# A change to a kernel

A Trainium2 kernel in raw Bass. Each change is traced through the code before it is run; then its result is given, and at the end why.

## The inputs

From the reference program:

~~~python
kernel_name = 'mk_prb_d1_jaxref_r8_4a0a99'
_drawn_inputs = setup_inputs
def setup_inputs(seed: int=0):
    np.random.seed(seed)
    _w = jnp.asarray
    def _L0_attn_setup():
        import jax, jax.numpy as jnp
        import numpy as np
        import math
        B, T, D = (4, 512, 128)
        H, DK, DV, C = (8, 128, 128, 64)
        def _rms_norm(x, eps=1e-06):
            return x * jax.lax.rsqrt(jnp.mean(x * x, axis=-1, keepdims=True) + eps)
        key = jax.random.key(seed)
        ks = jax.random.split(key, 7)
        s = 0.02
        return {'x': jax.random.normal(ks[0], (B, T, D), jnp.float32), 'Wq': jax.random.normal(ks[1], (H * DK, D), jnp.float32) * s, 'Wk': jax.random.normal(ks[2], (H * DK, D), jnp.float32) * s, 'Wv': jax.random.normal(ks[3], (H * DV, D), jnp.float32) * s, 'Wg': jax.random.normal(ks[4], (H, D), jnp.float32) * s, 'bg': jnp.full((H,), 3.0, jnp.float32), 'Wo': jax.random.normal(ks[5], (D, H * DV), jnp.float32) * s, 'qk_gain': jnp.asarray(4.0, jnp.float32)}
    _L0_attn_in = _L0_attn_setup()
    def _L0_ffn_setup():
        import jax, jax.numpy as jnp
        import numpy as np
        N, T, D = (4, 512, 128)
        NUM_EXPERTS = 8
        EXPERT_CAP = 2.0
        MLP_RATIO = 4
        HIDDEN = MLP_RATIO * D
        key = jax.random.key(seed)
        k1, k2, k3, k4 = jax.random.split(key, 4)
        x = jax.random.normal(k1, (N, T, D), dtype=jnp.float32)
        gate_w = jax.random.truncated_normal(k2, -2.0, 2.0, (D, NUM_EXPERTS), dtype=jnp.float32) * 0.02
        w1 = jax.random.normal(k3, (NUM_EXPERTS, D, HIDDEN), dtype=jnp.float32) * 0.02
        w2 = jax.random.normal(k4, (NUM_EXPERTS, HIDDEN, D), dtype=jnp.float32) * 0.02
        return {'x': x, 'gate_w': gate_w, 'w1': w1, 'w2': w2}
    _L0_ffn_in = _L0_ffn_setup()
    _d = {'L0_attn_x': _L0_attn_in['x'], 'L0_attn_Wq': _L0_attn_in['Wq'], 'L0_attn_Wk': _L0_attn_in['Wk'], 'L0_attn_Wv': _L0_attn_in['Wv'], 'L0_attn_Wg': _L0_attn_in['Wg'], 'L0_attn_bg': _L0_attn_in['bg'], 'L0_attn_Wo': _L0_attn_in['Wo'], 'L0_attn_qk_gain': _L0_attn_in['qk_gain'], 'L0_ffn_gate_w': _L0_ffn_in['gate_w'], 'L0_ffn_w1': _L0_ffn_in['w1'], 'L0_ffn_w2': _L0_ffn_in['w2']}
    _x0 = _d['L0_attn_x']
    _d['L0_attn_x'] = jax.random.normal(jax.random.fold_in(jax.random.key(seed), 1), (8, 256, 128), dtype=_x0.dtype)
    del _x0
    return _d
def setup_inputs(seed=0):
    import zlib
    import numpy as np
    out = dict(_drawn_inputs(seed))
    spreads = {'L0_attn_bg': (3.0, 0.6)}
    factors = {'L0_attn_Wg': 35.011, 'L0_ffn_gate_w': 8.0, 'L0_ffn_w1': 8.0, 'L0_ffn_w2': 8.0}
    for name, (base, spread) in spreads.items():
        noise = np.random.default_rng([zlib.crc32(name.encode()), seed]).standard_normal(out[name].shape)
        drawn = base * np.exp(spread * noise) if base else spread * noise
        out[name] = jnp.asarray(drawn.astype(out[name].dtype))
    for name, factor in factors.items():
        out[name] = (out[name] * factor).astype(out[name].dtype)
    return out
~~~

## The kernel

This version passes the check below. Parts that the changes do not touch are left out, as marked.

~~~python
import math
import concourse.bass as bass
from concourse import mybir
from contextlib import ExitStack
def norm_attention_and_expert_choice_ffn_kernel(
    nc: bass.Bass,
    x: bass.AP,
    Wq: bass.AP,
    Wk: bass.AP,
    Wv: bass.AP,
    Wg: bass.AP,
    bg: bass.AP,
    Wo: bass.AP,
    qk_gain: bass.AP,
    gate_w: bass.AP,
    w1: bass.AP,
    w2: bass.AP,
    out: bass.AP,
):
    fp32 = mybir.dt.float32
    fp32r = mybir.dt.float32r
    fp16 = mybir.dt.float16
# ... lines 23 to 25 left out
    ALU = mybir.AluOpType
    ACT = mybir.ActivationFunctionType
    AX = mybir.AxisListType
    ds = bass.ds
    P = 128
    B, T, D = x.shape
    HT = T // P
    NT = B * HT
    H = Wg.shape[0]
    C = 64
    G = 4
    GW = G * P
    E = gate_w.shape[1]
    F = w1.shape[2]
    FT = F // P
    K = 2 * T // E
    BP = B * K // P
    TOPS = 8
    LN_EPS, RMS_EPS = 1e-5, 1e-6
    NEG = -1.0e30
    TINY = 1.0e-15
    UNIT = 2.0 * P
    assert D == P and HT == 2 and T == 4 * C and H == 2 * G and 2 * K == P and B * E == 64 and E == H
    def bc(ap, *shape):
        return ap.broadcast_to(list(shape))
    ctx = ExitStack()
    with ctx:
        def sb(name, shape, dt=fp32):
            return ctx.enter_context(nc.sbuf_tensor(name, shape, dt))
        def sem(name):
            return ctx.enter_context(nc.semaphore(name))
        def sems(name, n):
            return [sem(f"{name}{i}") for i in range(n)]
        bank = [ctx.enter_context(nc.psum_tensor(f"bank{i}", [P, 512], fp32)) for i in range(8)]
        x_in = sb("x_in", [P, NT, D])
        xn_h = sb("xn_h", [P, NT, D], fp16)
        xn_l = sb("xn_l", [P, NT, D], fp16)
        decay = sb("decay", [P, B, H, 2])
        score_c = sb("score_c", [P, 1])
        cross_c = sb("cross_c", [P, 1])
        causal_b = sb("causal_b", [P, G * HT, C], bf16)
        ident = sb("ident", [P, P])
        ident_b = sb("ident_b", [P, P], bf16)
        slot_gate = sb("slot_gate", [P, E, BP])
        slot_tok = sb("slot_tok", [P, E, BP])
        tok_spread = sb("tok_spread", [B * E, E * K], fp16)
        pick_b = sb("pick_b", [B * E, B, P], fp16)
        tok_col = sb("tok_col", [P, HT])
        tok_row = sb("tok_row", [P, HT * T])
        w1_in = sb("w1_in", [P, E, F])
        w2_in = sb("w2_in", [P, E * FT, D])
        place = w1_in[:, :, :].rearrange("p e f -> p (e f)")
        xT = place[:, 0:NT * P]
        wv_in = place[:, NT * P:NT * P + H * D].rearrange("p (h d) -> p h d", h=H)
        wo_T = place[:, NT * P + H * D:NT * P + 2 * H * D].rearrange("p (h d) -> p h d", h=H)
        xn = sb("xn", [P, NT, D])
        gates_w = sb("gates_w", [P, H + E])
        bg_in = sb("bg_in", [P, H])
        later = sb("later", [P, P])
        whole = sb("whole", [P, P])
        w1_hl = [sb(f"w1_hl{i}", [P, 2, F], fp32r) for i in range(2)]
        w1h_s = sems("w1_hi", 2)
        w1l_s = sems("w1_lo", 2)
        xT_all = sb("xT_all", [P, B, 2, T], fp32r)
        proj_w = sb("proj_w", [P, 3, 2, H * P], fp32r)
        left = sb("left", [B * E, T])
        emask = sb("emask", [B * E, E])
        bmask = sb("bmask", [B * E, B])
        row_i = sb("row_i", [P, HT * T], i32)
        col_i = sb("col_i", [P, HT], i32)
        NSLOT = B * K
        picked = [xT_all[:, :, :, :].rearrange("p b c t -> p (b c t)")[:, 0:E * NSLOT],
                  proj_w[:, :, :, :].rearrange("p w c n -> p (w c n)")[:, 0:E * NSLOT]]
        picked = [part.rearrange("p (e s) -> p e s", e=E) for part in picked]
        with ExitStack() as c1:
            def sb1(name, shape, dt=fp32):
                return c1.enter_context(nc.sbuf_tensor(name, shape, dt))
            def sem1(name):
                return c1.enter_context(nc.semaphore(name))
            wq_in = sb1("wq_in", [P, H, D])
            wk_in = sb1("wk_in", [P, H, D])
            wo_in = sb1("wo_in", [P, H * P])
            gain_in = sb1("gain_in", [P, 1])
            sign = sb1("sign", [P, 1])
            gain_abs = sb1("gain_abs", [P, 1])
            causal = sb1("causal", [P, C])
            stats = sb1("stats", [P, NT, 6])
            mv = sb1("mv", [P, NT, 2])
            var = sb1("var", [P, NT])
            lnv = sb1("lnv", [P, NT])
            rs = sb1("rs", [P, NT])
            nw = sb1("nw", [P, NT])
            rstd = sb1("rstd", [P, NT])
            shift = sb1("shift", [P, NT])
            load_x = [sem1(f"load_x{m}") for m in range(4)]
            load_q, load_k, load_o, load_v = [sem1(f"load_w{c}") for c in "qkov"]
            load_s = sem1("load_s")
            load_g = sem1("load_gain")
            made = sem1("made")
            d = sem1("dve1")
            a = sem1("act1")
            pe_s = sem1("pe1")
            dve_at, act_at, pe_at = {}, {}, {}
            DVE_TILES = 11
            block = c1.enter_context(nc.Block())
            for n, name in enumerate(["q0", "q1", "k0", "k1", "xT0", "xT1", "xT2", "xT3", "woT0", "woT1"]):
                pe_at[name] = n + 1
            for n, name in enumerate(["ln_v", "rs", "q0", "q1"] + [f"xn{t}" for t in range(DVE_TILES, NT)] +
                                     ["k0", "k1", "xT0", "xTh0", "xT1", "xT2", "woT0"]):
                act_at[name] = n + 1
            steps = ["zero"]
            for m in range(5):
                steps += [f"st{t}" for t in range(4 * m, min(4 * m + 4, NT))]
                steps += [f"mv{t}" for t in range(max(4 * m - 4, 0), 4 * m)]
            steps += ["var", "sign0", "sign", "gain_abs", "cross_c", "score_c0", "score_c", "nw1", "nw2", "nw3", "rstd", "shift"]
            steps += [f"xn{t}" for t in range(DVE_TILES)]
            steps += ["q0", "q1", "k0", "k1", "xT3", "xTl0", "woT1"]
            for n, name in enumerate(steps):
                dve_at[name] = n + 1
            @block.sync
            def _(sp):
                x_v = x.rearrange("b (h p) d -> p (b h) d", p=P)
                for m in range(4):
                    sp.dma_start(x_in[:, 4 * m:4 * m + 4, :], x_v[:, 4 * m:4 * m + 4, :]).then_inc(load_x[m], 16)
                sp.dma_start(wq_in[:, :, :], Wq.rearrange("(h p) d -> p h d", p=P)).then_inc(load_q, 16)
                sp.dma_start(wk_in[:, :, :], Wk.rearrange("(h p) d -> p h d", p=P)).then_inc(load_k, 16)
                sp.dma_start(wo_in[:, :], Wo).then_inc(load_o, 16)
                sp.dma_start(wv_in[:, :, :], Wv.rearrange("(h p) d -> p h d", p=P)).then_inc(load_v, 16)
                for loaded in (*load_x, load_q, load_k, load_o, load_v):
                    sp.wait_ge(loaded, 16)
                sp.wait_ge(load_g, 16)
                sp.wait_ge(load_s, 48)
            @block.gpsimd
            def _(pool):
                n = 0
                def done(ins):
                    nonlocal n
                    n += 1
                    ins.then_inc(made, 1)
                    pool.wait_ge(made, n)
                done(pool.memset(ident[:, :], 0.0))
                done(pool.affine_select(out=ident[:, :], in_=ident[:, :], compare_op=ALU.not_equal, fill=1.0, base=0,
                                        pattern=[[-1, P]], channel_multiplier=1))
                done(pool.iota(row_i[:, :], pattern=[[1, HT * T]], base=0, channel_multiplier=0))
                done(pool.iota(col_i[:, :], pattern=[[P, HT]], base=0, channel_multiplier=1))
                done(pool.memset(later[:, :], 0.0))
                done(pool.memset(whole[:, :], 0.0))
                done(pool.memset(later[C:P, 0:C], 1.0))
                done(pool.memset(whole[0:C, :], 1.0))
                done(pool.memset(causal[:, :], 0.0))
                for c in range(2):
                    rows = causal[c * C:(c + 1) * C, :]
                    done(pool.affine_select(out=rows, in_=rows, compare_op=ALU.is_ge, fill=NEG, base=0,
                                            pattern=[[-1, C]], channel_multiplier=1))
                done(pool.tensor_copy(ident_b[:, :], ident[:, :]))
                done(pool.tensor_copy(causal_b[:, :, :], bc(causal[:, :].unsqueeze(1), P, G * HT, C)))
                assert n == 13
            @block.scalar
            def _(act):
                act.preload_act_table_set("natural_log_exp_and_others")
                act.dma_start(gain_in[:, :], qk_gain.partition_broadcast(P)).then_inc(load_g, 16)
                act.dma_start(gates_w[:, H:H + E], gate_w).then_inc(load_s, 16)
                act.dma_start(gates_w[:, 0:H], Wg.rearrange("h d -> d h"), allow_slow_non_contiguous=True)\
                   .then_inc(load_s, 16)
                act.dma_start(bg_in[:, :], bg.partition_broadcast(P)).then_inc(load_s, 16)
                n = 0
                def done(name, ins):
                    nonlocal n
                    n += 1
                    assert act_at[name] == n, name
                    ins.then_inc(a, 1)
                act.wait_ge(d, dve_at["var"])
                done("ln_v", act.activation(lnv[:, :], var[:, :], ACT.Ln))
                act.wait_ge(a, act_at["ln_v"])
                done("rs", act.activation(rs[:, :], lnv[:, :], ACT.Exp, scale=-0.5))
                def weight_hi(w, j):
                    name = f"{'qk'[w]}{j}"
                    act.wait_ge(pe_s, pe_at[name])
                    dst = proj_w[:, w, 0, j * GW:(j + 1) * GW]
                    if w:
                        done(name, act.activation(dst, bank[2 + 2 * w + j][:, :], ACT.Copy))
                    else:
                        act.wait_ge(d, dve_at["sign"])
                        done(name, act.activation(dst, bank[2 + 2 * w + j][:, :], ACT.Copy, scale=sign[:, 0:1]))
                weight_hi(0, 0)
                weight_hi(0, 1)
                act.wait_ge(d, dve_at["shift"])
                for t in range(DVE_TILES, NT):
                    done(f"xn{t}", act.activation(xn[:, t, :], x_in[:, t, :], ACT.Identity, scale=rstd[:, t:t + 1],
                                                  bias=shift[:, t:t + 1]))
                weight_hi(1, 0)
                weight_hi(1, 1)
                for m in range(3):
                    act.wait_ge(pe_s, pe_at[f"xT{m}"])
                    src = bank[(6 + m) % 8]
                    done(f"xT{m}", act.activation(xT[:, m * 512:(m + 1) * 512], src[:, :], ACT.Copy))
                    if m == 0:
                        done("xTh0", act.activation(xT_all[:, 0:2, 0, :], src[:, :].rearrange("p (b t) -> p b t", b=2),
                                                    ACT.Copy))
                act.wait_ge(pe_s, pe_at["woT0"])
                done("woT0", act.activation(wo_T[:, 0:G, :].rearrange("p h d -> p (h d)"), bank[6][:, :], ACT.Copy))
            @block.tensor
            def _(pe):
                n = 0
                def done(name, ins):
                    nonlocal n
                    n += 1
                    assert pe_at[name] == n, name
                    ins.then_inc(pe_s, 1)
                pe.wait_ge(made, 2)
                for w, (name, w_in, loaded) in enumerate((("q", wq_in, load_q), ("k", wk_in, load_k))):
                    pe.wait_ge(loaded, 16)
                    for j in range(2):
                        for h in range(G):
                            mm = pe.transpose(bank[2 + 2 * w + j][:, h * P:(h + 1) * P], w_in[:, G * j + h, :],
                                              ident[:, :])
                        done(f"{name}{j}", mm)
                for m in range(4):
                    pe.wait_ge(d, dve_at[f"xn{min(4 * m + 3, DVE_TILES - 1)}"])
                    if 4 * m + 3 >= DVE_TILES:
                        pe.wait_ge(a, act_at[f"xn{4 * m + 3}"])
                    for t in range(4):
                        mm = pe.transpose(bank[(6 + m) % 8][:, t * P:(t + 1) * P], xn[:, 4 * m + t, :], ident[:, :])
                    done(f"xT{m}", mm)
                pe.wait_ge(load_o, 16)
                for j in range(2):
                    pe.wait_ge(a, act_at[("xTh0", "xT1")[j]])
                    for h in range(G):
                        mm = pe.transpose(bank[6 + j][:, h * P:(h + 1) * P], wo_in[:, (G * j + h) * P:(G * j + h + 1) * P],
                                          ident[:, :])
                    done(f"woT{j}", mm)
            @block.vector
            def _(dve):
                n = 0
                def done(name, ins):
                    nonlocal n
                    n += 1
                    assert dve_at[name] == n, (name, n)
                    ins.then_inc(d, 1)
                def after(name):
                    dve.wait_ge(d, dve_at[name])
# ... lines 267 to 318 left out
                done("xT3", dve.tensor_copy(xT[:, 3 * 512:], bank[1][:, :]))
                dve.wait_ge(a, act_at["xTh0"])
                done("xTl0", dve.tensor_tensor(xT_all[:, 0:2, 1, :], xT[:, 0:512].rearrange("p (b t) -> p b t", b=2),
                                               xT_all[:, 0:2, 0, :].bitcast(fp32), ALU.subtract))
                dve.wait_ge(pe_s, pe_at["woT1"])
                done("woT1", dve.tensor_copy(wo_T[:, G:2 * G, :].rearrange("p h d -> p (h d)"), bank[7][:, :]))
                assert n == len(steps)
        NB = 4
        FIND = 8
        with ExitStack() as c2:
            def sb2(name, shape, dt=fp32):
                return c2.enter_context(nc.sbuf_tensor(name, shape, dt))
            def sem2(name):
                return c2.enter_context(nc.semaphore(name))
            def sems2(name, n):
                return [sem2(f"{name}{i}") for i in range(n)]
            onehot = [sb2(f"onehot{i}", [P, HT, E * K], fp16) for i in range(2)]
            tok_bc = [sb2(f"tok_bc{i}", [P, E * K], fp16) for i in range(2)]
            xs = sb2("xs", [P, 2, T], fp32r)
            z = sb2("z", [P, NT, H])
            za = sb2("za", [P, NT, H])
            zn = sb2("zn", [P, NT, H])
            logg = sb2("logg", [P, NT, H])
            gmax = sb2("gmax", [P, NT])
            gsh = sb2("gsh", [P, NT, E])
            gsum = sb2("gsum", [P, NT])
            ginv = sb2("ginv", [P, NT])
            probs = sb2("probs", [P, HT, B, E])
            top = sb2("top", [B * E, 2, K])
            top_i = sb2("top_i", [B * E, K], u32)
            best = sb2("best", [B * E, TOPS])
            best_i = sb2("best_i", [B * E, TOPS], u32)
            held = sb2("held", [B * E, 2])
            left_next = sb2("left_next", [B * E, T])
            top_t = sb2("top_t", [B * E, 2, K])
            qk = [sb2(f"qk{i}", [P, NB, GW]) for i in range(2)]
            junk = sb2("junk", [P, NB, G, P], bf16)
            ssq = [sb2(f"ssq{i}", [P, NB * G]) for i in range(2)]
            ms = sb2("ms", [P, NB * G])
            eps_c = sb2("eps_c", [P, NB * G])
            three_c = sb2("three_c", [P, NB * G])
            lms = sb2("lms", [P, NB * G])
            r0 = sb2("r0", [P, NB * G])
            nt = sb2("nt", [P, NB * G])
            vS = [sb2(f"vS{i}", [P, HT, GW]) for i in range(2)]
            qT = [sb2(f"qT{i}", [P, 2, G, T], fp16) for i in range(2)]
            kT = [sb2(f"kT{i}", [P, 2, G, T], fp16) for i in range(2)]
            sc = sb2("sc", [P, G * HT, C])
            ex = sb2("ex", [P, G * HT, C])
            smax = sb2("smax", [P, G * HT])
            ssum = sb2("ssum", [P, G * HT])
            sinv = sb2("sinv", [P, G * HT])
            AT = sb2("AT", [P, G, 3, P])
            s_zero = sem2("s_zero")
            split_s = sem2("tokens_split")
            xs_loaded = sem2("xs_loaded")
            experts_s = sem2("experts_loaded")
            pj = sems2("projected", 6)
            sq = sems2("squared", NB)
            raw = sems2("raw_copied", NB)
            vcp = sems2("v_copied", 2)
            mean = sems2("mean_sq", 2)
            lnm = sems2("ln_mean", 2)
            rsq = sems2("rsqrt", 2)
            newt = sem2("newton")
            nrm = sems2("normalised", 2)
            tr = sems2("transposed", NB)
            hi_s = sems2("hi_copied", NB)
            lo_s = sems2("lo_copied", NB)
            cross_s = sems2("cross_scores", 2)
            diag_s = sem2("chunk_scores")
            maxed = sem2("maxed")
            shifted = sem2("shifted")
            exped = sem2("exped")
            summed = sem2("summed")
            inverted = sem2("inverted")
            attn_s = sem2("attn_ready")
            ta = sem2("attn_turned")
            at_s = sem2("attn_T_copied")
            crossed = sems2("cross_weights", 2)
            av = sem2("weighted_values")
            summed_out = sem2("residual_added")
            topk = sem2("topk")
            rows_s = sem2("token_rows")
            early_pe = sem2("early_pe")
            early_act = sem2("early_act")
            masks_s = sem2("masks_made")
            early_dve = sem2("early_dve")
            pe_n = {name: n + 1 for n, name in enumerate(["logits", "n0", "n1", "decay", "probsT"])}
            act_n = {name: n + 1 for n, name in enumerate(["zexp", "zln", "gexp", "n0", "n1", "decay2", "decay3"])}
            dve_n = {name: n + 1 for n, name in enumerate(["z", "zn", "za", "gmax", "gsh", "logg", "gsum", "ginv",
                                                           "probs", "n0", "n1", "decay", "left"])}
            slots = sem2("slots_turned")
            asked = sem2("tokens_spread")
            spread = sem2("tokens_copied")
            hot = sem2("onehots")
            gath = sem2("gathered")
            gath_h = sem2("gathered_hi")
            gath_l = sem2("gathered_lo")
            PJB = [bank[0], bank[1], bank[6]]
            TRB = [bank[2], bank[3]]
            DB, XB, OB = bank[4], bank[5], bank[7]
            block = c2.enter_context(nc.Block())
            @block.sync
            def _(sp):
                src = xT_all[:, :, :, :].bitcast(fp32).rearrange("p b c t -> p b (c t)")
                dst = xs[:, :, :].bitcast(fp32).rearrange("p c t -> p (c t)")
                sp.wait_ge(split_s, 2)
                sp.dma_start(dst, src[:, 2, :]).then_inc(xs_loaded, 16)
                sp.wait_ge(early_pe, pe_n["n1"])
                sp.wait_ge(split_s, 6)
                sp.dma_start(w1_in[:, :, :], w1.rearrange("e d f -> d e f")).then_inc(experts_s, 16)
                sp.dma_start(w2_in[:, :, :], w2.rearrange("e (f p) d -> p (e f) d", p=P)).then_inc(experts_s, 16)
                with sp.Fori(3, B) as b:
                    sp.wait_ge(pj[5], 2 * b)
                    sp.dma_start(dst, src[:, ds(b, 1), :].rearrange("p o t -> p (o t)")).then_inc(xs_loaded, 16)
                sp.wait_ge(xs_loaded, 16 * (B - 2))
                sp.wait_ge(experts_s, 32)
            @block.tensor
            def _(pe):
# ... lines 439 to 464 left out
                PARTS = ((1, 0), (0, 1), (0, 0))
# ... lines 466 to 506 left out
                def values(b, g, h, fresh=False):
# ... lines 508 to 514 left out
                    for n, (blk, src, dst) in enumerate(((0, 0, 0), (2, 0, 1), (1, 1, 1))):
                        mm = pe.matmul(OB[:, dst * D:(dst + 1) * D], AT[:, h, blk, :],
                                       vS[g][:, src, h * P:(h + 1) * P], start=(g == 0 and h == 0 and n == 0),
                                       stop=(g == 1 and h == G - 1 and n > 0), skip_group_check=True)
# ... lines 519 to 536 left out
                def step(b, g, last=False, fresh=False):
                    nb, ng = (b, 1) if g == 0 else (b + 1, 0)
                    pb, pg = (b, 0) if g == 1 else (b - 1, 1)
                    if not last:
                        project(nb, ng, 0)
                    turn(b, g, 1)
                    if not last:
                        project(nb, ng, 1)
                        project(nb, ng, 2)
                    turn(b, g, 2)
                    turn_attn(pb, pg)
                    turn(b, g, 3)
                    if not last:
                        project(nb, ng, 3)
                        project(nb, ng, 4)
                    for h in range(G):
                        values(pb, pg, h, fresh)
                    if last:
                        pe.wait_ge(topk, FIND * (K // TOPS) + 3)
                        ask(0, 0, first=True)
                        ask(0, 1, first=True)
                    else:
                        project(nb, ng, 5)
                    cross(b, g, 0)
                    chunk(b, g)
                    if not last:
                        turn(nb, ng, 0)
                    cross(b, g, 1)
                def router_logits():
                    for t in range(NT):
                        mm = pe.matmul(DB[:, t * (H + E):(t + 1) * (H + E)], xT[:, t * P:(t + 1) * P], gates_w[:, :],
                                       start=True, stop=True)
                    mm.then_inc(early_pe, 1)
# ... lines 570 to 575 left out
                def log_decays():
                    pe.wait_ge(early_dve, dve_n["logg"])
                    by_tile = logg[:, :, :].rearrange("p (b t) h -> p t b h", t=HT)
                    BH = B * H
# ... lines 580 to 619 left out
                step(1, 0)
                with pe.Fori(1, B - 1) as j:
                    step(j, 1)
                    step(j + 1, 0)
# ... lines 624 to 637 left out
                for h in range(G):
                    values(B - 1, 1, h)
                with pe.Fori(2, B // 2 - 1) as j:
                    for k in range(2):
                        ask(j + 1, k)
# ... lines 643 to 646 left out
            def _(act):
# ... lines 648 to 657 left out
                def rsqrt(b, g, t):
                    u = 2 * b + g
                    cols = slice(t * 2 * G, (t + 1) * 2 * G)
                    act.wait_ge(mean[t], u + 1)
                    act.activation(lms[:, cols], ms[:, cols], ACT.Ln, scale=1.0 / P).then_inc(lnm[t], 1)
                    act.wait_ge(lnm[t], u + 1)
                    act.activation(r0[:, cols], lms[:, cols], ACT.Exp, scale=-0.5).then_inc(rsq[t], 1)
                def hi(b, g, k):
                    dst = (qT, kT)[k % 2][g][:, 0, :, (k // 2) * P:(k // 2 + 1) * P]
                    act.wait_ge(tr[k], 2 * b + g + 1)
                    act.activation(dst, TRB[k % 2][:, :].rearrange("p (h t) -> p h t", h=G), ACT.Copy)\
                       .then_inc(hi_s[k], 1)
                def value(b, g, t, fresh=False):
                    u = 2 * b + g
                    act.wait_ge(pj[NB + t], u + 1)
                    if not fresh:
                        act.wait_ge(av, u - 1)
                    act.activation(vS[g][:, t, :], PJB[1 + t][:, :], ACT.Copy).then_inc(vcp[t], 1)
                def exps(b, g):
                    act.wait_ge(shifted, 2 * b + g + 1)
                    act.activation(ex[:, :, :], sc[:, :, :], ACT.Exp, scale=score_c[:, 0:1]).then_inc(exped, 1)
                def attn_T(b, g):
                    act.wait_ge(ta, 2 * b + g + 1)
                    for t in range(HT):
                        for c in range(2):
                            rows = slice(c * C, (c + 1) * C)
                            ins = act.activation(AT[rows, :, t, rows],
                                                 DB[t * C:(t + 1) * C, :].rearrange("p (h c) -> p h c", h=G)[:, :, rows],
                                                 ACT.Copy)
                    ins.then_inc(at_s, 1)
# ... lines 688 to 697 left out
                def step(b, g, last=False, fresh=False):
                    nb, ng = (b, 1) if g == 0 else (b + 1, 0)
                    pb, pg = (b, 0) if g == 1 else (b - 1, 1)
                    hi(b, g, 0)
                    exps(pb, pg)
                    if not last:
                        square(nb, ng, 0)
                    hi(b, g, 1)
                    if not last:
                        square(nb, ng, 1)
                    attn_T(pb, pg)
                    if not last:
                        rsqrt(nb, ng, 0)
                    hi(b, g, 2)
                    hi(b, g, 3)
                    if last:
                        copy_tokens(0, 0, first=True)
                        copy_tokens(0, 1, first=True)
                    else:
                        square(nb, ng, 2)
                        square(nb, ng, 3)
                        value(nb, ng, 0, fresh)
                        rsqrt(nb, ng, 1)
                        value(nb, ng, 1, fresh)
                def router_exps():
                    act.wait_ge(early_dve, dve_n["za"])
                    act.activation(za[:, :, :], za[:, :, :], ACT.Exp, scale=-1.0).then_inc(early_act, 1)
                    act.wait_ge(early_act, act_n["zexp"])
                    act.activation(za[:, :, :], za[:, :, :], ACT.Ln, bias=1.0).then_inc(early_act, 1)
                    act.wait_ge(early_dve, dve_n["gsh"])
                    act.activation(gsh[:, :, :], gsh[:, :, :], ACT.Exp).then_inc(early_act, 1)
                def value_weights_hi():
                    for j in range(2):
                        act.wait_ge(early_pe, pe_n[f"n{j}"])
                        act.activation(proj_w[:, 2, 0, j * GW:(j + 1) * GW], (XB, OB)[j][:, :], ACT.Copy)\
                           .then_inc(early_act, 1)
                def decays():
                    act.wait_ge(early_pe, pe_n["decay"])
                    for k in range(2):
                        act.activation(decay[:, :, :, k].rearrange("p b h -> p (b h)"),
                                       DB[:, k * B * H:(k + 1) * B * H], ACT.Exp, scale=-1.0).then_inc(early_act, 1)
                square(0, 0, 0, fresh=True)
                square(0, 0, 1, fresh=True)
                rsqrt(0, 0, 0)
                square(0, 0, 2, fresh=True)
                square(0, 0, 3, fresh=True)
                rsqrt(0, 0, 1)
                router_exps()
                hi(0, 0, 0)
                square(0, 1, 0, fresh=True)
                hi(0, 0, 1)
                square(0, 1, 1, fresh=True)
                rsqrt(0, 1, 0)
                hi(0, 0, 2)
                hi(0, 0, 3)
                value_weights_hi()
                decays()
                square(0, 1, 2, fresh=True)
                square(0, 1, 3, fresh=True)
                value(0, 0, 0, fresh=True)
                value(0, 0, 1, fresh=True)
                rsqrt(0, 1, 1)
                value(0, 1, 0, fresh=True)
                value(0, 1, 1, fresh=True)
                act.wait_ge(s_zero, 3)
                step(0, 1)
                step(1, 0)
                with act.Fori(1, B - 1) as j:
                    step(j, 1)
                    step(j + 1, 0)
                step(B - 1, 1, last=True)
                exps(B - 1, 1)
                for k in range(2):
                    copy_tokens(1, k)
                    gathered_hi(0, k)
                attn_T(B - 1, 1)
                act.preload_act_table_set("gelu_apprx_tanh_and_others")
                with act.Fori(1, B // 2 - 1) as j:
                    for k in range(2):
                        copy_tokens(j + 1, k)
                        gathered_hi(j, k)
                for k in range(2):
                    gathered_hi(B // 2 - 1, k)
            @block.gpsimd
            def _(pool):
                pool.memset(eps_c[:, :], P * RMS_EPS).then_inc(s_zero, 1)
                pool.memset(three_c[:, :], 3.0 * P).then_inc(s_zero, 1)
                pool.wait_ge(s_zero, 2)
                def split_tokens(m):
                    src = xT[:, m * 512:(m + 1) * 512].rearrange("p (b t) -> p b t", b=2)
                    hi, lo = xT_all[:, 2 * m:2 * m + 2, 0, :], xT_all[:, 2 * m:2 * m + 2, 1, :]
                    pool.tensor_copy(hi, src).then_inc(split_s, 1)
                    pool.wait_ge(split_s, 2 * m - 1)
                    pool.tensor_tensor(lo, src, hi.bitcast(fp32), ALU.subtract).then_inc(split_s, 1)
                def normalise(b, g, t):
                    u = 2 * b + g
                    cols = slice(t * 2 * G, (t + 1) * 2 * G)
                    pool.wait_ge(sq[2 * t + 1], u + 1)
                    pool.tensor_tensor(ms[:, cols], ssq[g][:, cols], eps_c[:, cols], ALU.add).then_inc(mean[t], 1)
                    n0 = 8 * u + 4 * t
                    pool.wait_ge(rsq[t], u + 1)
                    pool.tensor_tensor(nt[:, cols], r0[:, cols], r0[:, cols], ALU.mult).then_inc(newt, 1)
                    pool.wait_ge(newt, n0 + 1)
                    pool.tensor_tensor(nt[:, cols], nt[:, cols], ms[:, cols], ALU.mult).then_inc(newt, 1)
                    pool.wait_ge(newt, n0 + 2)
                    pool.tensor_tensor(nt[:, cols], three_c[:, cols], nt[:, cols], ALU.subtract).then_inc(newt, 1)
                    pool.wait_ge(newt, n0 + 3)
                    pool.tensor_tensor(nt[:, cols], nt[:, cols], r0[:, cols], ALU.mult).then_inc(newt, 1)
                    pool.wait_ge(newt, n0 + 4)
                    pool.wait_ge(raw[2 * t + 1], u + 1)
                    rows = qk[g][:, 2 * t:2 * t + 2, :].rearrange("p k (h d) -> p (k h) d", h=G)
                    pool.tensor_tensor(rows, rows, bc(nt[:, cols].unsqueeze(2), P, 2 * G, P), ALU.mult)\
                        .then_inc(nrm[t], 1)
                def token_rows(b):
                    rows = ds(HT * b, HT)
                    pool.tensor_copy(xn_h[:, rows, :], xn[:, rows, :]).then_inc(rows_s, 1)
                    pool.wait_ge(rows_s, 2 * b + 1)
                    pool.tensor_tensor(xn_l[:, rows, :], xn[:, rows, :], xn_h[:, rows, :], ALU.subtract)\
                        .then_inc(rows_s, 1)
                split_tokens(1)
                for t in range(HT):
                    normalise(0, 0, t)
                pool.memset(AT[:, :, :, :], 0.0).then_inc(s_zero, 1)
                for t in range(HT):
                    normalise(0, 1, t)
                split_tokens(2)
                split_tokens(3)
                token_rows(0)
                with pool.Fori(1, B) as b:
                    for g in range(2):
                        for t in range(HT):
                            normalise(b, g, t)
                    token_rows(b)
                pool.wait_ge(experts_s, 32)
                for e in range(2):
                    pool.tensor_copy(w1_hl[e][:, 0, :], w1_in[:, e, :]).then_inc(w1h_s[e], 1)
                    pool.wait_ge(w1h_s[e], 1)
                    pool.tensor_tensor(w1_hl[e][:, 1, :], w1_in[:, e, :], w1_hl[e][:, 0, :].bitcast(fp32),
                                       ALU.subtract).then_inc(w1l_s[e], 1)
            @block.vector
            def _(dve):
                def raw_copy(b, g, k):
                    dve.wait_ge(sq[k], 2 * b + g + 1)
                    dve.tensor_copy(qk[g][:, k, :], PJB[k % 3][:, :]).then_inc(raw[k], 1)
                def lo(b, g, k):
                    cols = slice((k // 2) * P, (k // 2 + 1) * P)
                    w = (qT, kT)[k % 2][g]
                    dve.wait_ge(hi_s[k], 2 * b + g + 1)
                    dve.tensor_tensor(w[:, 1, :, cols], TRB[k % 2][:, :].rearrange("p (h t) -> p h t", h=G),
                                      w[:, 0, :, cols], ALU.subtract).then_inc(lo_s[k], 1)
                def softmax_shift(b, g):
                    u = 2 * b + g
                    dve.wait_ge(diag_s, u + 1)
                    scores = DB[:, :].rearrange("p (j s) -> p j s", s=C)
                    dve.tensor_reduce(smax[:, :], scores, AX.X, ALU.max).then_inc(maxed, 1)
                    dve.wait_ge(maxed, u + 1)
                    dve.tensor_tensor(sc[:, :, :], scores, bc(smax[:, :].unsqueeze(2), P, G * HT, C),
                                      ALU.subtract).then_inc(shifted, 1)
                def softmax_norm(b, g):
                    u = 2 * b + g
                    dve.wait_ge(exped, u + 1)
                    dve.reduce_sum(ssum[:, :], ex[:, :, :], AX.X).then_inc(summed, 1)
                    dve.wait_ge(summed, u + 1)
                    dve.reciprocal(sinv[:, :], ssum[:, :]).then_inc(inverted, 1)
                    dve.wait_ge(inverted, u + 1)
                    dve.tensor_tensor(ex[:, :, :], ex[:, :, :], bc(sinv[:, :].unsqueeze(2), P, G * HT, C), ALU.mult)\
                       .then_inc(attn_s, 1)
                def cross_weights(b, g, n):
                    dve.wait_ge(cross_s[n], 2 * b + g + 1)
                    src = XB[:, :].rearrange("p (h t) -> p h t", h=2)
                    heads = slice(2 * n, 2 * n + 2)
                    ends = XB[0:C, :].rearrange("p (h k t) -> p h k t", h=2, t=C)[:, :, 0:4:3, :]
                    dve.tensor_scalar(AT[0:C, heads, 0:2, C:P], ends, cross_c[0:C, 0:1], None, ALU.mult)
                    w = decay[:, ds(b, 1), g * G + 2 * n:g * G + 2 * n + 2, :].rearrange("p o h k -> p (o h) k")
                    dve.tensor_tensor(AT[:, heads, 2, :].rearrange("p h (k t) -> p h k t", k=2),
                                      src[:, :, C:3 * C].rearrange("p h (k t) -> p h k t", k=2),
                                      bc(w.unsqueeze(3), P, 2, 2, C), ALU.mult).then_inc(crossed[n], 1)
                def residual(b):
                    dve.wait_ge(av, 2 * b + 2)
                    rows = x_in[:, ds(HT * b, HT), :].rearrange("p h d -> p (h d)")
                    dve.tensor_tensor(rows, rows, OB[:, 0:T], ALU.add).then_inc(summed_out, 1)
                def find(r):
                    if not isinstance(r, int) or r:
                        dve.wait_ge(topk, FIND * r - 3)
                        dve.tensor_copy(top[:, 0, ds((r - 1) * TOPS, TOPS)], best[:, :]).then_inc(topk, 1)
# ... lines 883 to 926 left out
                def step(b, g, last=False):
                    nb, ng = (b, 1) if g == 0 else (b + 1, 0)
                    pb, pg = (b, 0) if g == 1 else (b - 1, 1)
                    softmax_shift(pb, pg)
                    lo(b, g, 0)
                    softmax_norm(pb, pg)
                    lo(b, g, 1)
                    if not last:
                        raw_copy(nb, ng, 0)
                        raw_copy(nb, ng, 1)
                    cross_weights(pb, pg, 1)
                    if last:
                        find(b)
                        tokens_of_slots()
                    lo(b, g, 2)
                    lo(b, g, 3)
                    if last:
                        onehots(0, 0, first=True)
                        onehots(0, 1, first=True)
                    else:
                        raw_copy(nb, ng, 2)
                        raw_copy(nb, ng, 3)
                        if g == 1:
                            find(b)
                    if g == 0:
                        residual(pb)
                    cross_weights(b, g, 0)
                def done(ins):
                    ins.then_inc(early_dve, 1)
                def after(name):
                    dve.wait_ge(early_dve, dve_n[name])
# ... lines 958 to 965 left out
                                                  op0=ALU.mult, op1=ALU.add))
                    done(dve.tensor_reduce(gmax[:, :], lg[:, :, H:H + E], AX.X, ALU.max))
                    after("gmax")
                    done(dve.tensor_tensor(gsh[:, :, :], lg[:, :, H:H + E], bc(gmax[:, :].unsqueeze(2), P, NT, E),
                                           ALU.subtract))
                def router_probs():
                    dve.wait_ge(early_act, act_n["zln"])
                    done(dve.tensor_tensor(logg[:, :, :], za[:, :, :], zn[:, :, :], ALU.add))
                    dve.wait_ge(early_act, act_n["gexp"])
                    done(dve.reduce_sum(gsum[:, :], gsh[:, :, :], AX.X))
                    after("gsum")
                    done(dve.reciprocal(ginv[:, :], gsum[:, :]))
                    after("ginv")
                    done(dve.tensor_tensor(
                        probs[:, :, :, :].rearrange("p h b e -> p b h e"),
                        gsh[:, :, :].rearrange("p (b h) e -> p b h e", h=HT),
                        bc(ginv[:, :].rearrange("p (b h) -> p b h", h=HT).unsqueeze(3), P, B, HT, E), ALU.mult))
                def value_weights_lo():
                    for j in range(2):
                        dve.wait_ge(early_act, act_n[f"n{j}"])
                        cols = slice(j * GW, (j + 1) * GW)
                        done(dve.tensor_tensor(proj_w[:, 2, 1, cols], (XB, OB)[j][:, :],
                                               proj_w[:, 2, 0, cols].bitcast(fp32), ALU.subtract))
                def decays_and_probs():
                    dve.wait_ge(early_act, act_n["decay3"])
                    flat = decay[:, :, :, :].rearrange("p b h k -> p (b h k)")
                    done(dve.tensor_scalar(flat, flat, cross_c[:, 0:1], None, ALU.mult))
                    dve.wait_ge(early_pe, pe_n["probsT"])
                    done(dve.tensor_copy(left[:, :], XB[0:B * E, 0:T]))
                rows = ident[0:B * E, 0:B * E].rearrange("p (b e) -> p b e", b=B)
                dve.reduce_sum(emask[:, :], rows.rearrange("p b e -> p e b"), AX.X).then_inc(masks_s, 1)
                dve.reduce_sum(bmask[:, :], rows, AX.X).then_inc(masks_s, 1)
                dve.wait_ge(masks_s, 2)
                dve.tensor_copy(pick_b[:, :, :], bc(bmask[:, :].unsqueeze(2), B * E, B, P)).then_inc(masks_s, 1)
                dve.tensor_copy(tok_row[:, :], row_i[:, :]).then_inc(masks_s, 1)
                dve.tensor_copy(tok_col[:, :], col_i[:, :]).then_inc(masks_s, 1)
                dve.wait_ge(masks_s, 5)
                for k in range(NB):
                    raw_copy(0, 0, k)
                gates_and_router()
                router_probs()
                lo(0, 0, 0)
                lo(0, 0, 1)
                raw_copy(0, 1, 0)
                raw_copy(0, 1, 1)
                lo(0, 0, 2)
                lo(0, 0, 3)
                value_weights_lo()
                raw_copy(0, 1, 2)
                raw_copy(0, 1, 3)
                decays_and_probs()
                after("left")
                dve.wait_ge(s_zero, 3)
                cross_weights(0, 0, 0)
                step(0, 1)
                step(1, 0)
                with dve.Fori(1, B - 1) as j:
                    step(j, 1)
                    step(j + 1, 0)
                step(B - 1, 1, last=True)
                softmax_shift(B - 1, 1)
                cross_weights(B - 1, 1, 1)
                softmax_norm(B - 1, 1)
                for k in range(2):
                    onehots(1, k)
                    gathered_lo(0, k)
                slot_rows()
                for k in range(2):
                    onehots(2, k)
                    gathered_lo(1, k)
                residual(B - 1)
                with dve.Fori(2, B // 2 - 1) as j:
                    for k in range(2):
                        onehots(j + 1, k)
                        gathered_lo(j, k)
                for k in range(2):
                    gathered_lo(B // 2 - 1, k)
        with ExitStack() as c3:
            def sb3(name, shape, dt=fp32):
                return c3.enter_context(nc.sbuf_tensor(name, shape, dt))
            def sem3(name):
                return c3.enter_context(nc.semaphore(name))
            def sems3(name, n):
                return [sem3(f"{name}{i}") for i in range(n)]
            hid = [sb3(f"hid{i}", [P, FT, NSLOT]) for i in range(2)]
            back = [sb3(f"back{i}", [P, BP, 2 * T], fp32r) for i in range(2)]
            y = [sb3(f"y{i}", [P, BP, D]) for i in range(2)]
            y_hl = [sb3(f"y_hl{i}", [P, 2, BP, D], fp32r) for i in range(2)]
            moe = sb3("moe", [P, NT * P], bf16)
            up = sems3("up_done", FT)
            gelu = sems3("gelu_done", FT)
            down = sem3("down_done")
            gated = sem3("gated")
            y_hi = sem3("y_hi")
            y_lo = sem3("y_lo")
            back_s = sem3("scatter_ready")
            scat = sem3("scattered")
            moe_s = sem3("moe_rounded")
            moe_t = sem3("moe_turned")
            res_s = sem3("summed_up")
            out_s = sem3("stored")
            ACC = bank[0:4]
            UPB = [bank[4], bank[5], bank[6]]
            YB = [bank[7], bank[4]]
            block = c3.enter_context(nc.Block())
            out_v = out.rearrange("b (h p) d -> p (b h) d", p=P)
            @block.sync
            def _(sp):
                for m in range(4):
                    sp.wait_ge(res_s, m + 1)
                    sp.dma_start(out_v[:, 4 * m:4 * m + 4, :], x_in[:, 4 * m:4 * m + 4, :]).then_inc(out_s, 16)
                sp.wait_ge(out_s, 64)
            @block.tensor
            def _(pe):
# ... lines 1080 to 1120 left out
                downs(2, 0, 1)
                with pe.Fori(2, E // 2) as j:
                    ups(2 * j, 0, j)
                    scatter(2 * j - 2, 0)
# ... lines 1125 to 1138 left out
            def _(act):
                def gelus(j, first=False):
                    for par in range(2):
                        e = 2 * j + par
                        for f in range(FT):
                            act.wait_ge(up[f], e + 1)
                            if f == 0 and not first:
                                act.wait_ge(down, e - 1)
                            act.activation(hid[par][:, f, :], UPB[(f + par) % 3][:, :], ACT.Gelu_apprx_tanh)\
                               .then_inc(gelu[f], 1)
                gelus(0, first=True)
                with act.Fori(1, E // 2) as j:
                    gelus(j)
                for m in range(4):
                    act.wait_ge(scat, E + m)
                    act.activation(moe[:, m * 512:(m + 1) * 512], ACC[m][:, :], ACT.Copy).then_inc(moe_s, 1)
            @block.vector
            def _(dve):
                def split_w1(par, j):
                    dve.wait_ge(up[FT - 1], 2 * j + par - 1)
                    src = w1_in[:, ds(2 * j + par, 1), :].rearrange("p o f -> p (o f)")
                    dve.tensor_copy(w1_hl[par][:, 0, :], src).then_inc(w1h_s[par], 1)
                    dve.wait_ge(w1h_s[par], j + 1)
                    dve.tensor_tensor(w1_hl[par][:, 1, :], src, w1_hl[par][:, 0, :].bitcast(fp32),
                                      ALU.subtract).then_inc(w1l_s[par], 1)
                def expert(e, par, j, peel=False, last=False, bank_y=YB[0]):
                    for s in range(BP):
                        if s == 0 and not peel:
                            dve.wait_ge(scat, e - 1)
                        dve.tensor_scalar(back[par][:, s, :], tok_row[:, :],
                                          slot_tok[:, ds(e, 1), s:s + 1].rearrange("p o k -> p (o k)"), None,
                                          ALU.is_equal).then_inc(back_s, 1)
                    if not last:
                        split_w1(par, j + 1)
                    dve.wait_ge(down, e + 1)
                    dve.tensor_tensor(y[par][:, :, :], bank_y[:, :].rearrange("p (s d) -> p s d", s=BP),
                                      bc(slot_gate[:, ds(e, 1), :].rearrange("p o s -> p (o s)").unsqueeze(2), P, BP, D),
                                      ALU.mult).then_inc(gated, 1)
                    dve.wait_ge(gated, e + 1)
                    dve.tensor_copy(y_hl[par][:, 0, :, :], y[par][:, :, :]).then_inc(y_hi, 1)
                    dve.wait_ge(y_hi, e + 1)
                    dve.tensor_tensor(y_hl[par][:, 1, :, :], y[par][:, :, :], y_hl[par][:, 0, :, :].bitcast(fp32),
                                      ALU.subtract).then_inc(y_lo, 1)
                for par in range(2):
                    expert(par, par, 0, peel=True)
                with dve.Fori(1, E // 2 - 1) as j:
                    for par in range(2):
                        expert(2 * j + par, par, j)
                for par in range(2):
                    expert(E - 2 + par, par, E // 2 - 1, last=True, bank_y=YB[par])
                for m in range(4):
                    dve.wait_ge(moe_t, m + 1)
                    dve.tensor_tensor(x_in[:, 4 * m:4 * m + 4, :], x_in[:, 4 * m:4 * m + 4, :],
                                      bank[4 + m][:, :].bitcast(bf16)[:, 0:512].rearrange("p (t d) -> p t d", t=4),
                                      ALU.add).then_inc(res_s, 1)
_INS = ['L0_attn_x', 'L0_attn_Wq', 'L0_attn_Wk', 'L0_attn_Wv', 'L0_attn_Wg', 'L0_attn_bg', 'L0_attn_Wo',
        'L0_attn_qk_gain', 'L0_ffn_gate_w', 'L0_ffn_w1', 'L0_ffn_w2']
_OUTS = [((8, 256, 128), 'float32')]
def kernel(**inputs):
    import numpy as _np
    import concourse.bacc as _bacc
    from concourse import mybir as _mybir
    from concourse.bass_utils import run_bass_kernel_spmd as _run
    nc = _bacc.Bacc("TRN2", target_bir_lowering=False, num_devices=1)
    arrays, args = {}, []
    for name in _INS:
# ... lines 1205 to 1208 left out
        args.append(nc.dram_tensor(f"in_{name}_dram", a.shape, _mybir.dt.from_np(a.dtype), kind="ExternalInput").ap())
    for i, (shape, dtype) in enumerate(_OUTS):
        dt = _mybir.dt.from_np(_np.dtype(dtype))
        args.append(nc.dram_tensor(f"out_{i}_dram", shape, dt, kind="ExternalOutput").ap())
# ... lines 1213 to 1217 left out
~~~

## The check

Each version is built for the chip and then run in the instruction-level simulator with its race detector on. The run must end, and the outputs must be finite and agree with the reference within bounds. A version can fail by a data race, a semaphore race, a deadlock, NaN or inf, wrong values, a read of memory that it has not written, or a refusal by the build. The simulator fills memory that was never written with NaN and refuses most reads of bytes that still belong to an earlier tile.

## Change 1, to the kernel above

~~~diff
--- before.py
+++ after.py
@@ -97,6 +97,7 @@
         picked = [xT_all[:, :, :, :].rearrange("p b c t -> p (b c t)")[:, 0:E * NSLOT],
                   proj_w[:, :, :, :].rearrange("p w c n -> p (w c n)")[:, 0:E * NSLOT]]
         picked = [part.rearrange("p (e s) -> p e s", e=E) for part in picked]
+        AT = sb("AT", [P, G, 3, P])
         with ExitStack() as c1:
             def sb1(name, shape, dt=fp32):
                 return c1.enter_context(nc.sbuf_tensor(name, shape, dt))
@@ -179,7 +180,8 @@
                                             pattern=[[-1, C]], channel_multiplier=1))
                 done(pool.tensor_copy(ident_b[:, :], ident[:, :]))
                 done(pool.tensor_copy(causal_b[:, :, :], bc(causal[:, :].unsqueeze(1), P, G * HT, C)))
-                assert n == 13
+                done(pool.memset(AT[:, :, :, :], 0.0))
+                assert n == 14
             @block.scalar
             def _(act):
                 act.preload_act_table_set("natural_log_exp_and_others")
@@ -368,7 +370,6 @@
             smax = sb2("smax", [P, G * HT])
             ssum = sb2("ssum", [P, G * HT])
             sinv = sb2("sinv", [P, G * HT])
-            AT = sb2("AT", [P, G, 3, P])
             s_zero = sem2("s_zero")
             split_s = sem2("tokens_split")
             xs_loaded = sem2("xs_loaded")
@@ -759,7 +760,6 @@
                 rsqrt(0, 1, 1)
                 value(0, 1, 0, fresh=True)
                 value(0, 1, 1, fresh=True)
-                act.wait_ge(s_zero, 3)
                 step(0, 1)
                 step(1, 0)
                 with act.Fori(1, B - 1) as j:
@@ -814,20 +814,25 @@
                     pool.wait_ge(rows_s, 2 * b + 1)
                     pool.tensor_tensor(xn_l[:, rows, :], xn[:, rows, :], xn_h[:, rows, :], ALU.subtract)\
                         .then_inc(rows_s, 1)
+                def normalise_unit(b, g):
+                    for t in range(HT):
+                        normalise(b, g, t)
+                normalise_unit(0, 0)
+                normalise_unit(0, 1)
                 split_tokens(1)
-                for t in range(HT):
-                    normalise(0, 0, t)
-                pool.memset(AT[:, :, :, :], 0.0).then_inc(s_zero, 1)
-                for t in range(HT):
-                    normalise(0, 1, t)
+                normalise_unit(1, 0)
                 split_tokens(2)
+                normalise_unit(1, 1)
                 split_tokens(3)
+                normalise_unit(2, 0)
                 token_rows(0)
-                with pool.Fori(1, B) as b:
-                    for g in range(2):
-                        for t in range(HT):
-                            normalise(b, g, t)
-                    token_rows(b)
+                normalise_unit(2, 1)
+                token_rows(1)
+                with pool.Fori(3, B) as b:
+                    normalise_unit(b, 0)
+                    token_rows(b - 1)
+                    normalise_unit(b, 1)
+                token_rows(B - 1)
                 pool.wait_ge(experts_s, 32)
                 for e in range(2):
                     pool.tensor_copy(w1_hl[e][:, 0, :], w1_in[:, e, :]).then_inc(w1h_s[e], 1)
~~~

### Trace

1. The hunks, in order.
 - Hunk 1 (-97): `AT = sb("AT", [P, G, 3, P])` is allocated in the outer scope. AT has 4*3*128 fp32 values, or 6144 bytes per partition.
 - Hunk 2 (-179): the first block's Pool stream gains `done(pool.memset(AT[:, :, :, :], 0.0))`, and its assert becomes 14. Semaphore `made`.
 - Hunk 3 (-368): `AT = sb2(...)` goes away.
 - Hunk 4 (-759): the scalar stream of block 2 loses `act.wait_ge(s_zero, 3)`, between `value(0, 1, 1, fresh=True)` and `step(0, 1)`.
 - Hunk 5 (-814): the Pool stream of block 2 is reordered. The AT memset with its `.then_inc(s_zero, 1)` goes away. `normalise`, `split_tokens` and `token_rows` are interleaved differently, and the Fori is now (3, B). Semaphores `s_zero`, `split_s`, `newt`, `mean`, `nrm`, `rows_s`.

2. Space for AT. In scope c2 the total does not change, since 6144 bytes move from inner to outer. Scope c1 holds wq_in, wk_in and wo_in at 4096 bytes each plus small tensors, far less than c2. Scope c3 holds hid 16384, back 16384, y 4096, y_hl 8192 and moe 4096, which is 49152, and with AT 55296. Scope c2 already held qk 16384, vS 8192, qT 8192, kT 8192, AT 6144, junk 4096, onehot 4096, sc and ex 4096, tok_bc 2048 and xs 2048, or 63488 before its smaller tensors. The peak stays c2's unchanged one, so space closes.

3. The new memset. Before it, Pool counts 9 instructions through `causal`, 2 affine_selects and 2 copies, or 13. The memset is number 14, and `assert n == 14` agrees. `pool.wait_ge(made, n)` after it waits for 14 increments, all its own. The operand is fp32 in SBUF, which Pool may write. The only printed reader of `made` by value on another engine is `pe.wait_ge(made, 2)`, which is reached before and after alike. Block 2 starts after block 1 has ended, and Pool's last wait there covers the memset. Zeros are therefore in AT before `cross_weights` or `attn_T` write their parts of it. The allocation is distinct from the c1 tensors, so no bytes are shared.

4. The removed increment. The printed increments of `s_zero` before the change are three: `pool.memset(eps_c[:, :], P * RMS_EPS).then_inc(s_zero, 1)`, `pool.memset(three_c[:, :], 3.0 * P).then_inc(s_zero, 1)` and the AT memset. After the change two remain, so the value stops at 2. The waits on it need listing. Pool has `pool.wait_ge(s_zero, 2)`, which is met. Act had `wait_ge(s_zero, 3)`, removed by hunk 4. Does any other engine wait?

5. The vector stream of block 2 prints, after `decays_and_probs()` and `after("left")`:
 `dve.wait_ge(s_zero, 3)`
 `cross_weights(0, 0, 0)`
 No hunk touches the vector stream; the five hunks end in the Pool stream. This wait therefore remains and asks for 3 where the printed increments give 2. Could an omitted line add the third? In the passing code Pool's wait for 2 and the waits for 3 match exactly the three Pool memsets. An extra increment from another engine would let either wait pass without the memset it guards, which the race check of the passing version would meet. The printed increments thus account for the full count.

6. What stalls behind it. The vector queue is in order, so `cross_weights(0, 0, 0)` never issues and `crossed[0]` gets no first increment. The DVE `step(0, 1)` never runs, so `softmax_shift(0, 0)` never increments `shifted`. On the scalar engine `step(0, 1)` does `hi(0, 1, 0)` and then `exps(0, 0)`, whose `act.wait_ge(shifted, 1)` is never met. Pool passes the early work but needs `sq[1] >= 3` in `normalise(1, 0, 0)`. That square is issued in the scalar `step(0, 1)` after `exps(0, 0)`, so Pool stops too. The bodies of `values` and `turn_attn` on the tensor engine are partly left out, but the scalar, vector and Pool stops need no line of theirs. The block cannot end.

7. Is there an earlier fault in the reordering? `split_tokens(1)` waits for `split_s >= 1`, m=2 for 3 and m=3 for 5, each after its own hi copy, and the calls stay in order 1, 2, 3. Counts agree.

8. `newt` uses `n0 = 8 * u + 4 * t`. The static units are u = 0 to 5: (0,0), (0,1), (1,0), (1,1), (2,0), (2,1). The Fori runs b = 3..7, so u = 6 to 15. First trip: n0 = 48 at (3, 0, 0), after 6 units of 8 increments. Middle trip b=5: 80. Last b=7: u=14 gives 112. All are met by Pool's own increments.

9. `token_rows` is called for 0, 1, then b-1 = 2..6 in the loop and 7 after it. `rows_s` waits are 2b+1: for b=2, 4 earlier plus 1 is 5, which agrees; for b=7, 15. Rows `ds(HT * b, HT)` cover 0..15 once each.

10. Does moving the splits later form a second cycle? Sync's first DMA to `xs` needs `split_s` 2. `split_tokens(1)` now follows `normalise_unit(0, 1)`, which needs squares of units 0 and 1 only; in the scalar stream those are issued before `step(0, 1)`. The source of units 0 and 1 in the left-out `project` is not printed, but block 1 fills `xT_all[:, 0:2]` by `xTh0` and `xTl0`. Batch 3's DMA follows sync's `wait_ge(split_s, 6)`. `split_tokens(3)` comes after `normalise_unit(1, 1)`, which does not need batch 3. No cycle shows there.

11. The w1 DMA into `w1_in`, whose bytes hold `xT`, waits for `split_s` 6 and `early_pe` n1. Both still cover the split reads of `xT`, since the lo instruction reads `src` and gives the sixth increment. That closes on the same line as before the change.

12. Weighing. The space, AT's initial zeros, the Pool counts and the xT reuse all close. One fault is certain on every schedule: `dve.wait_ge(s_zero, 3)` remains while only two increments of `s_zero` do. No earlier printed access on the way there is left unordered by the change. The forecast is a hang, with the vector engine waiting for ever ahead of `cross_weights(0, 0, 0)` and the other engines stopping behind it.

Verdict before the run: it deadlocks (chance of passing: 2 in 100).

### Result

The version deadlocked.

~~~text
DeadlockException: Deadlock detected!
simulate(): machine quiescent with 41 timeline(s) still parked — deadlock:
  core 0 I-1436: parked on SemWait { wait: SyncWait { sync_type: semaphore, id: 163, ant_name: Some("shifted"), wait_mode: sem_ge_imm, wait_value: Some(1), wait_reg: None }, receive_overhead_ns: 8 }
  core 0 I-1831: parked on SemWait { wait: SyncWait { sync_type: semaphore, id: 129, ant_name: Some("squared1"), wait_mode: sem_ge_imm, wait_value: Some(3), wait_reg: None }, receive_overhead_ns: 35 }
  core 0 I-2138: parked on SemWait { wait: SyncWait { sync_type: semaphore, id: 118, ant_name: Some("s_zero"), wait_mode: sem_ge_imm, wait_value: Some(3), wait_reg: None }, receive_overhead_ns: 11 }
  core 0 I-310: parked on SemWait { wait: SyncWait { sync_type: semaphore, id: 119, ant_name: Some("tokens_split"), wait_mode: sem_ge_imm, wait_value: Some(6), wait_reg: None }, receive_overhead_ns: 0 }
  core 0 I-507: parked on SemWait { wait: SyncWait { sync_type: semaphore, id: 170, ant_name: Some("cross_weights0"), wait_mode: sem_ge_imm, wait_value: Some(1), wait_reg: None }, receive_overhead_ns: 29 }
[cut]
~~~

## Trying a fix

Steps 4 to 6 found it: I-2138 is the vector engine's `s_zero` wait for 3, left with two increments; `shifted` 1, `squared1` 3 and `cross_weights0` 1 wait behind it. Block 1 already zeroes AT, so the stale wait must go; the message is cut.

~~~diff
--- before.py
+++ after.py
@@ -1021,5 +1021,4 @@
                 decays_and_probs()
                 after("left")
-                dve.wait_ge(s_zero, 3)
                 cross_weights(0, 0, 0)
                 step(0, 1)
~~~

Without the wait, `cross_weights(0, 0, 0)` needs only `cross_s[0]`; the zeros in AT are ordered by `made` 14 and the end of block 1. The wait also ordered the vector engine after early Pool work, but `cross_weights` reads nothing Pool writes in block 2. The reordered Pool stream runs beyond its stop for the first time; its printed counts close, and left-out tensor lines remain the main risk. Chance of passing: 90 in 100.

The patched version passed the check.

The pass, in the simulator and not on a chip, confirms that the surviving wait stood alone in the way: the patch cures the fault and keeps the early memset and the new Pool order. It gives up only the order behind Pool's early work that the wait also supplied. No other printed wait on `s_zero` asks for more than 2. The new Pool order was not tested alone, so its worth is not proven.

## Why change 1 failed

The rule is the code's arithmetic: a wait for at least 3 is never met when only two increments of its semaphore remain, each adding 1 and run once. In the original kernel the memset of AT gave the third, so the same instruction that zeroed AT released its users. A chip would hang too (not run); the Trainium skill's page on debugging hangs lists unsatisfiable semaphore waits as a usual cause.

The trace in hindsight. The forecast was right. Step 5 decided it, by setting the surviving `dve.wait_ge(s_zero, 3)` against the two increments counted in step 4, and that comparison holds. Step 6 predicted two further parked waits, and the message prints both. Step 5 also argued that no left-out line adds an increment, and its reason was too broad: an extra increment ordered after a wait, or after the increments that the wait counted, would be safe and need not show as a race. The park on `s_zero` shows that no left-out line gave the third before the stop. Step 10 rested partly on the left-out `project`. Step 11 says that both waits cover the split reads of `xT`; only the wait for `split_s` 6 does. The patched version keeps the new Pool order and the early AT memset, so its pass settles, for the simulator, the doubts of steps 2, 3 and 7 to 11.

To carry over. When a change removes or moves an instruction that increments a semaphore, list every wait on that semaphore on every engine and compare each threshold with the increments that are left; removing the wait on one engine does not remove its twin on another.
